# A change to a kernel

A Trainium2 kernel in raw Bass. Each change is traced through the code before it is run; then its result is given, and at the end why.

## The kernel

This version passes the check below. Parts that the changes do not touch are left out, as marked.

~~~python
import math
from contextlib import ExitStack
import concourse.bass as bass
from concourse import mybir
F32 = mybir.dt.float32
ALU = mybir.AluOpType
ACT = mybir.ActivationFunctionType
AX = mybir.AxisListType
P = 128
VECTORS = ['cond_w', 'cond2_w', 'cond_u', 'cond2_u', 'tm_u', 'ln1_g', 'ln1_b', 'ln2_g', 'ln2_b',
           'mu_r', 'mu_k', 'mu_v', 'cm_mu_r', 'cm_mu_k']
SQUARES = ['Wr', 'Wk', 'Wv', 'Wout', 'cWr', 'cWk', 'cWv']
# ... lines 13 to 15 left out
ROUTED_SCALE = 2.5
# ... lines 17 to 20 left out
    def did(self, instruction):
        instruction.then_inc(self.sem, 1)
        self.n += 1
# ... lines 24 to 27 left out
def build(nc, A):
    B, C, T = A['xT'].shape
    K = C // P
    E = A['gateT'].shape[1]
    LAT = A['fc1T'].shape[1]
    KL = LAT // P
    INTER = A['w1T'].shape[2]
    KI = INTER // P
    SH = A['upT'].shape[1]
    KS = SH // P
    TT = T // P
    NT = B * TT
# ... lines 40 to 49 left out
    with ctx:
        limit = 212800 // 4
        arena = ctx.enter_context(nc.sbuf_tensor("arena", [P, limit], F32))
# ... lines 53 to 71 left out
        out_scale = small[:, 4:8]
# ... lines 73 to 85 left out
        H = place(K, T + 1)
# ... lines 87 to 93 left out
        XA = place(2, T)
        XF = place(K, T)
        QF = place(2, T)
        RS, TMP = (place(T) for _ in range(2))
        def q2_again(b, m):
            return SIGS[:, m - 2] if isinstance(b, int) and b == B - 1 and m >= 2 else QF[:, m % 2]
        def qf_loaded(b, m):
            if isinstance(b, int) and b == B - 1 and m >= 2:
                return S[f'last_q2_loaded{m}'], 16, 16
            return S[f'qf_loaded{m % 2}'], 16, 16 * (2 * b + m // 2 + 1)
        def xs_out(b, m):
            return XS[:, b, m] if isinstance(b, int) and b == B - 1 else QF[:, m % 2]
        at_keys = top[0]
        KV = place(2, T)
        EK, EV = (place(T) for _ in range(2))
        EU, EUV = (place(2, T) for _ in range(2))
        F = place(2, 2, T)
        INV = place(T)
        Q2 = place(2, T)
        ZROW = NR[:, 0, 0:LAT]
        ZEROS = 8
        RKV = ((0, 1, 2), (3, 4, 7))
        R2_BANK, K2_BANK, V2_BANK, O_BANK = (3, 4, 7, 0), (1, 2, 3, 4), (7, 0, 1, 2), (3, 4, 7, 3)
        def V(name, k):
            return vec[:, VECTORS.index(name), k:k + 1]
        def bank(n):
            return psum[:, n, :]
        S = {n: sem(n) for n in '''
            params_loaded ones_ready cond_summed cond_ready coeffs_ready
# ... lines 123 to 129 stand in the diff
            r_evac k_evac v_evac o_evac r2_evac k2_evac k2_ready v2_evac
            xf_loaded qf_loaded0 qf_loaded1 last_q2_loaded2 last_q2_loaded3
            xnew_ready xnew_sig xs_ready xs_stored0 xs_stored1
            dve_step act_step sp_settled
            up_loaded down_loaded fg_loaded bias_loaded fg_mm logits_copied rows_copied sig_ready
            selected ranked routed ident_ready slots_zeroed0 slots_zeroed1 zero_ready scattered
            up_mm up_relu up_ready down_mm down_evac w1_loaded w2_loaded
            xg_loaded0 xg_loaded1 xg_loaded2 xg_loaded3 y_stored0 y_stored1 y_stored2 y_stored3
            t1_mm xT_copied m1_mm h_relu h_ready t2_mm hT_copied m2_mm y_copied
            combined yT_mm yT_ready fc2_loaded fc2_mm out_ready out_stored0
            '''.split()}
        w_loaded = {n: sem("loaded_" + n) for n in SQUARES}
        xs_in = [sem(f"xs_in{b}") for b in range(B)]
        gathered = [sem(f"gathered{q}") for q in range(4)]
        def item(i, half, b, k, w, par):
            return dict(i=i, half=half, b=b, k=k, w=w, par=par, prev=None)
        first_items = [item(k, k // 2, 0, k, 0, k % 2) for k in range(K)]
        ORDER = [(1, 0)] + [(0, k) for k in range(K)] + [(1, k) for k in range(1, K)]
        def body_items(b):
            return [item(8 * b + j, 4 * b + j // 2, b - 1 if w else b + 1, k, w, j % 2)
# ... lines 150 to 152 left out
        def view(dram, b):
            return dram[b].rearrange("(k p) t -> p k t", p=P)
# ... lines 155 to 159 left out
        XS = place(B, K, T)
        UPW = place(K, SH)
        DOWNW = place(KS, C)
# ... lines 163 to 168 left out
        FG = place(K, LAT + E)
        BIAS = place(E)
        SC = place(NT, E)
        assert top[0] <= region2 + K * T
        SB, SEL, EQ, PRE, RM, CW = (place(NT, E) for _ in range(6))
# ... lines 174 to 178 left out
        CNT, TOT = (place(NT) for _ in range(2))
# ... lines 180 to 194 left out
        YL = place(KL, T)
        YR = place(NT, LAT)
# ... lines 197 to 199 left out
        HS = place(KS, T)
# ... lines 201 to 204 left out
        IDENT = place(P)
# ... lines 206 to 210 left out
        after = top[0]
# ... lines 212 to 214 left out
        XTB = place(2, 2, KL, P)
        HB = place(2, 2, INTER)
        HTB = place(2, 2, KI, P)
        assert top[0] <= rings_end
        top[0] = after
        def ld(sp, dst, name):
            return sp.dma_start(dst, A[name].rearrange("(k p) d -> p k d", p=P))
        def pair(dram, i):
            return dram[bass.ds(2 * i, 2)].rearrange("c p d -> p c d")
        def xg_load(sp, i, q, h):
            if not (isinstance(i, int) and i < 4):
# ... lines 226 to 232 left out
        def part2_early_sp(sp, bs):
            if 0 in bs:
# ... lines 235 to 237 left out
                sp.dma_start(BIAS, A['bias'].partition_broadcast(P)).then_inc(S['bias_loaded'], 16)
            for q in range(2):
                sp.wait_ge(S[f'xs_stored{q}'], 16 * 2 * (bs[-1] + 1))
            for b in bs:
                sp.dma_start(XS[:, b], view(xs_dram, b)).then_inc(xs_in[b], 16)
# ... lines 243 to 245 left out
        def part2_sp(sp):
# ... lines 247 to 249 left out
            w1 = A['w1T'].rearrange("e (k p) i -> p e k i", p=P)
            w2 = A['w2T'].rearrange("e (k p) i -> p e k i", p=P)
# ... lines 252 to 258 left out
            sp.wait_ge(S['up_mm'], KS * 2)
            load_w1(0)
            sp.wait_ge(S['up_mm'], KS * 3)
# ... lines 262 to 279 left out
            sp.dma_start(XS[:, B - 1], view(xs_dram, B - 1)).then_inc(xs_in[B - 1], 16)
            ld(sp, DOWNW, 'downT').then_inc(S['down_loaded'], 16)
            ld(sp, FC2, 'fc2T').then_inc(S['fc2_loaded'], 16)
            for b in range(B):
                for m in range(K):
                    sp.wait_ge(S['out_ready'], 4 * b + m + 1)
                    sp.dma_start(view(A['out'], b)[:, m, :], XN[:, b, m]).then_inc(S['out_stored0'], 16)
            sp.wait_ge(S['out_stored0'], 16 * B * K)
        def part3_pool(pool):
# ... lines 289 to 307 left out
            for n in range(NT):
                for j in range(TOPK):
                    pool.indirect_dma_start(rows_in, bass.IndirectOffsetOnAxis(ap=POSU[:, n, j:j + 1], axis=0),
# ... lines 311 to 314 left out
            for n in range(NT):
                if n >= 4:
                    pool.wait_ge(S['combined'], n - 3)
                for j in range(TOPK):
                    pool.indirect_dma_start(GB[:, n % 4, j], None, rows_out,
                                            bass.IndirectOffsetOnAxis(ap=POSU[:, n, j:j + 1], axis=0))\
                        .then_inc(gathered[n % 4], 16)
        FG_BANK = [n % 3 if n < 8 else 5 + n % 3 for n in range(NT)]
        def fg_tiles(pe, tiles):
            for n in tiles:
# ... lines 325 to 327 left out
                if tt == 0:
                    pe.wait_ge(*((xs_in[b], 16) if b < B - 1 else (S['xs_ready'], 4 * B)))
                if n == 8:
                    pe.wait_ge(S['v2_evac'], 4 * B)
                if 3 <= n < 8 or n >= 11:
                    pe.wait_ge(S['rows_copied'], n - 2)
                    pe.wait_ge(S['logits_copied'], n - 2)
                for k in range(K):
                    ins = pe.matmul(bank(FG_BANK[n])[:, 0:LAT + E], XS[:, b, k, tt * P:(tt + 1) * P], FG[:, k],
                                    start=(k == 0), stop=(k == K - 1))
                ins.then_inc(S['fg_mm'], 1)
        def logits(act, tiles):
            for n in tiles:
                act.wait_ge(S['fg_mm'], n + 1)
                act.activation(SC[:, n], bank(FG_BANK[n])[:, LAT:LAT + E], ACT.Copy).then_inc(S['logits_copied'], 1)
        def rows(dve, tiles):
            for n in tiles:
                dve.wait_ge(S['logits_copied'], n + 1)
                dve.tensor_copy(XLR[:, n], bank(FG_BANK[n])[:, 0:LAT]).then_inc(S['rows_copied'], 1)
        def part2_pe(pe):
            def product(out, w, x, m, kt):
# ... lines 349 to 355 stand in the diff
                    n = KS * b + m
# ... lines 357 to 363 stand in the diff
                    n = K * b + m
                    if n >= 2:
                        pe.wait_ge(S['down_evac'], n - 1)
                    product(bank(3 + n % 2), DOWNW, [HS[:, k] for k in range(KS)], m, KS).then_inc(S['down_mm'], 1)
            fg_tiles(pe, range(8, NT))
            def ranks():
                pe.wait_ge(S['selected'], 1)
                pe.wait_ge(S['ident_ready'], 2)
# ... lines 372 to 378 stand in the diff
                return [nc.values_load(EBU[0:1, bass.ds(2 * i + c, 1)], engines=(mybir.EngineType.PE,), min_val=0,
                                       max_val=E - 1, skip_runtime_bounds_check_because="the routing caps it")
                        for c in range(2)]
            def t1(i, q, h):
                pe.wait_ge(S[f'xg_loaded{q}'], 16 * h + 16)
                if not (isinstance(i, int) and i < 2):
                    pe.wait_ge(S['xT_copied'], i - 1)
                for c in range(2):
                    for k in range(KL):
                        ins = pe.transpose(bank(q % 2)[:, (c * KL + k) * P:(c * KL + k + 1) * P],
                                           XGB[:, q, c, k * P:(k + 1) * P], IDENT)
                ins.then_inc(S['t1_mm'], 1)
            def m1(i, q, h, e):
                pe.wait_ge(S['xT_copied'], i + 1)
                if not (isinstance(i, int) and i < 2):
                    pe.wait_ge(S['h_relu'], i - 1)
                for c in range(2):
                    for k in range(KL):
                        ins = pe.matmul(bank(2 + q % 2)[:, c * INTER:(c + 1) * INTER], XTB[:, q % 2, c, k],
                                        W1[:, bass.ds(e[c], 1), k].rearrange("p o i -> p (o i)"),
                                        start=(k == 0), stop=(k == KL - 1))
                ins.then_inc(S['m1_mm'], 1)
            def t2(i, q, h):
                pe.wait_ge(S['h_ready'], i + 1)
                if not (isinstance(i, int) and i < 2):
                    pe.wait_ge(S['hT_copied'], i - 1)
                for c in range(2):
                    for k in range(KI):
                        ins = pe.transpose(bank(4 + q % 2)[:, (c * KI + k) * P:(c * KI + k + 1) * P],
                                           HB[:, q % 2, c, k * P:(k + 1) * P], IDENT)
                ins.then_inc(S['t2_mm'], 1)
            def m2(i, q, h, e):
                pe.wait_ge(S['hT_copied'], i + 1)
                if not (isinstance(i, int) and i < 2):
                    pe.wait_ge(S['y_copied'], i - 1)
                for c in range(2):
                    for k in range(KI):
                        ins = pe.matmul(bank(6 + q % 2)[:, c * LAT:(c + 1) * LAT], HTB[:, q % 2, c, k],
                                        W2[:, bass.ds(e[c], 1), k].rearrange("p o i -> p (o i)"),
                                        start=(k == 0), stop=(k == KI - 1))
                ins.then_inc(S['m2_mm'], 1)
# ... lines 420 to 439 left out
            pe.wait_ge(S['up_relu'], KS * 3)
# ... lines 441 to 448 left out
            def latent(b):
                if b == 0:
                    pe.wait_ge(S['fc2_loaded'], 16)
                    pe.wait_ge(S['up_relu'], KS * B)
                for tt in range(TT):
# ... lines 454 to 457 left out
                    for k in range(KL):
                        ins = pe.transpose(bank(5 + k)[:, tt * P:(tt + 1) * P], YR[:, n, k * P:(k + 1) * P], IDENT)
                    ins.then_inc(S['yT_mm'], 1)
# ... lines 461 to 467 left out
            shared(3, lambda: latent(0))
            for b in range(1, B):
                latent(b)
        def part2_act(act, step):
# ... lines 472 to 475 left out
            act.activation(SC, SC, ACT.Sigmoid).then_inc(S['sig_ready'], 1)
            def shared(b):
                for m in range(KS):
                    n = KS * b + m
                    act.wait_ge(S['up_mm'], n + 1)
                    if m == 0 and b:
                        act.wait_ge(S['down_mm'], K * b)
                    act.activation(HS[:, m], bank(n % 3), ACT.Relu).then_inc(S['up_relu'], 1)
                    if m % 2:
                        act.wait_ge(S['up_relu'], n + 1)
                        act.activation(HS[:, m - 1:m + 1], HS[:, m - 1:m + 1], ACT.Square).then_inc(S['up_ready'], 1)
            shared(0)
            shared(1)
            shared(2)
            def relu(i, q, h):
                act.wait_ge(S['m1_mm'], i + 1)
                if not (isinstance(i, int) and i < 2):
# ... lines 493 to 495 left out
            def hT(i, q, h):
                act.wait_ge(S['t2_mm'], i + 1)
                if not (isinstance(i, int) and i < 2):
# ... lines 499 to 501 left out
            def result(i, q, h):
                act.wait_ge(S['m2_mm'], i + 1)
                if not (isinstance(i, int) and i < 4):
# ... lines 505 to 525 left out
            shared(3)
        def part2_dve(dve, step):
            def did(ins):
                step.did(ins)
                step.wait()
            rows(dve, range(8, NT))
# ... lines 532 to 544 left out
            did(dve.tensor_tensor(SB, SC, bias, ALU.add))
            groups = SB.rearrange("p n (g e) -> p (n g) e", g=G)
            for j in range(NT * G):
                ins = dve.max(M8[:, j], groups[:, j])
            did(ins)
# ... lines 550 to 556 left out
            did(dve.tensor_tensor(RK, RK, RE, ALU.add))
            did(dve.tensor_reduce(GM, RK, AX.X, ALU.add))
            did(dve.tensor_scalar(GM, GM, float(TOPG), None, ALU.is_lt))
            did(dve.tensor_scalar(OFF, GM, 1e30, -1e30, ALU.mult, ALU.add))
            spread = lambda v: v.rearrange("p n (g o) -> p (n g) o", o=1).to_broadcast([P, NT * G, EG])
            did(dve.tensor_tensor(groups, groups, spread(GM), ALU.mult))
            did(dve.tensor_tensor(groups, groups, spread(OFF), ALU.add))
            for n in range(NT):
                ins = dve.max(T8[:, n], SB[:, n])
            did(ins)
            eighth = T8[:, :, TOPK - 1:TOPK].to_broadcast([P, NT, E])
            dve.tensor_tensor(SEL, SB, eighth, ALU.is_gt)
            did(dve.tensor_tensor(EQ, SB, eighth, ALU.is_equal))
            dve.tensor_reduce(CNT, SEL, AX.X, ALU.add)
            flat = lambda v: v.rearrange("p n e -> p (n e)")
            did(dve.tensor_tensor_scan(flat(PRE), flat(RM), flat(EQ), 0.0, ALU.mult, ALU.add))
            did(dve.tensor_scalar(CNT, CNT, -1.0, float(TOPK), ALU.mult, ALU.add))
            over = lambda v: v.rearrange("p (n o) -> p n o", o=1).to_broadcast([P, NT, E])
            did(dve.tensor_tensor(PRE, PRE, over(CNT), ALU.is_le))
            did(dve.tensor_tensor(EQ, EQ, PRE, ALU.mult))
# ... lines 577 to 587 stand in the diff
            total = INC[:, :, NT - 1:NT].to_broadcast([P, E, NT])
            ramp = JCOL.rearrange("p (o j) -> p o j", o=1).to_broadcast([P, E, NT])
            dve.wait_ge(S['ident_ready'], 2)
            did(dve.tensor_tensor(PRE.rearrange("p n e -> p (n e)").rearrange("p (e n) -> p e n", n=NT), total, ramp, ALU.is_gt))
            did(dve.tensor_reduce(NBK, PRE.rearrange("p n e -> p (n e)").rearrange("p (e n) -> p e n", n=NT), AX.X, ALU.add))
            did(dve.tensor_tensor_scan(ENDB, MANY[:, 0:2].rearrange("p a n -> p (a n)"), NBK, 0.0, ALU.mult, ALU.add))
            did(dve.tensor_tensor(START, ENDB, NBK, ALU.subtract))
            did(dve.tensor_scalar(START, START, float(P), 1.0, ALU.mult, ALU.add))
            did(dve.tensor_tensor(INC, INC, COL, ALU.subtract))
            did(dve.tensor_tensor(INC, INC, START.rearrange("p (e o) -> p e o", o=1).to_broadcast([P, E, NT]), ALU.add))
            did(dve.tensor_tensor(SB, bank(5).rearrange("p (n e) -> p n e", n=NT), INC.rearrange("p e n -> p n e"), ALU.add))
            did(dve.tensor_tensor(SB, SB, SEL, ALU.mult))
            for n in range(NT):
                ins = dve.max(T8[:, n], SB[:, n])
# ... lines 602 to 607 stand in the diff
            did(dve.tensor_tensor(EQ3, EQ3, CW.rearrange("p n (o e) -> p n o e", o=1).to_broadcast([P, NT, TOPK, E]), ALU.mult))
            did(dve.tensor_reduce(W8, EQ3, AX.X, ALU.add))
            ends = ENDB.rearrange("p (o e) -> p o e", o=1).to_broadcast([P, NB, E])
            did(dve.tensor_tensor(EBL, ends, ICOL.rearrange("p (i o) -> p i o", o=1).to_broadcast([P, NB, E]), ALU.is_le))
            did(dve.tensor_reduce(EBF, EBL, AX.X, ALU.add))
            dve.tensor_scalar(EBU, EBF, float(E - 1), None, ALU.min).then_inc(S['routed'], 1)
            down(dve, 1)
            down(dve, 2)
            def xT(i, q, h):
                dve.wait_ge(S['t1_mm'], i + 1)
                if not (isinstance(i, int) and i < 2):
                    dve.wait_ge(S['m1_mm'], i - 1)
                dve.tensor_copy(XTB[:, q % 2].rearrange("p c k s -> p (c k s)"), bank(q % 2)).then_inc(S['xT_copied'], 1)
            def hidden(i, q, h):
                dve.wait_ge(S['h_relu'], i + 1)
                dve.tensor_tensor(HB[:, q % 2], HB[:, q % 2], HB[:, q % 2], ALU.mult).then_inc(S['h_ready'], 1)
            def four(h, last):
                for q in range(4):
                    if not (last and q > 1):
                        xT(4 * h + q + 2, (q + 2) % 4, h + (q + 2) // 4)
                    if not (last and q > 2):
                        hidden(4 * h + q + 1, (q + 1) % 4, h + (q + 1) // 4)
            xT(0, 0, 0)
            xT(1, 1, 0)
# ... lines 632 to 648 left out
            def out(b):
# ... lines 650 to 652 left out
                for k in range(KL):
                    ins = dve.tensor_copy(YL[:, k], bank(5 + k))
                ins.then_inc(S['yT_ready'], 1)
# ... lines 656 to 674 left out
            dve.tensor_tensor(XN[:, b, m], XN[:, b, m], bank(3 + n % 2), ALU.add).then_inc(S['down_evac'], 1)
        def down(dve, b):
            for m in range(K):
                down_tile(dve, b, m)
        block = ctx.enter_context(nc.Block())
        @block.sync
        def _(sp):
            sp.dma_start(vec, A['vectors'].rearrange("p (v k) -> p v k", k=K)).then_inc(S['params_loaded'], 16)
            sp.dma_start(condT, A['condT']).then_inc(S['params_loaded'], 16)
            def settle():
                sp.sem_inc(S['sp_settled'], 1)
            def load_key(it):
                par = it['par']
                if not (isinstance(it['i'], int) and it['i'] < 2):
                    sp.wait_ge(S['euv_ready'], it['i'] - 1)
                settle()
                sp.dma_start(KV[:, par], view(A['fT'], it['b'])[:, it['k'], :]).then_inc(S[f'k_loaded{par}'], 16)
            def store_q2(it):
                ring = it['k'] % 2
                sp.wait_ge(S['fin_done'], it['i'] + 1)
# ... lines 695 to 701 stand in the diff
            def load_x_again(b):
                sp.dma_start(XF, view(A['xT'], b)).then_inc(S['xf_loaded'], 16)
            def load_final(b, m):
                if m == 0:
                    sp.wait_ge(S['q2_stored0'], 16 * (2 * b + 2))
                    sp.wait_ge(S['q2_stored1'], 16 * (2 * b + 2))
                    settle()
                if isinstance(b, int) and b == B - 1 and m >= 2:
                    sp.wait_ge(S['gates_ready'], 4 * B)
                elif m >= 2:
                    sp.wait_ge(S[f'xs_stored{m % 2}'], 16 * (2 * b + m // 2))
                settle()
                sp.dma_start(q2_again(b, m), view(q2_dram, b)[:, m, :]).then_inc(*qf_loaded(b, m)[:2])
            def store_xs(b, m):
                sp.wait_ge(S['xs_ready'], 4 * b + m + 1)
                settle()
                sp.dma_start(view(xs_dram, b)[:, m, :], xs_out(b, m)).then_inc(S[f'xs_stored{m % 2}'], 16)
            def final(b):
                for m in range(K):
                    store_xs(b, m)
                    if m + 2 < K and not (isinstance(b, int) and b == B - 1):
# ... lines 723 to 733 left out
            def iteration(b, prev, nxt, items, following):
                for n, it in enumerate(items):
# ... lines 736 to 743 left out
                    if nxt and n == 1:
                        load_x(b + 1, 0)
                        load_x(b + 1, 1)
                    if nxt and prev and n == 5:
                        load_x(b + 1, 2)
                        load_x(b + 1, 3)
                    if not nxt and n == K:
                        load_x_again(b - 1)
                        load_final(b - 1, 0)
                        load_final(b - 1, 1)
                if prev:
                    store_q2(items[-1])
                else:
                    load_x(b + 1, 2)
                    load_x(b + 1, 3)
                if not nxt:
                    part2_early_sp(sp, range(B - 2))
                elif prev:
                    load_x_again(b - 1)
                    load_final(b - 1, 0)
                    load_final(b - 1, 1)
                if prev:
                    final(b - 1)
            for it in first_items[:2]:
                load_key(it)
            for n in SQUARES[:3]:
                sp.dma_start(W[n], A[n].rearrange("(k p) d -> p k d", p=P)).then_inc(w_loaded[n], 16)
# ... lines 771 to 782 stand in the diff
            iteration(B - 1, True, False, last_items, None)
            load_x_again(B - 1)
            for m in range(K):
                load_final(B - 1, m)
            part2_early_sp(sp, range(B - 2, B - 1))
            final(B - 1)
            part2_sp(sp)
        @block.gpsimd
        def _(pool):
            def mid(it):
                i, par = it['i'], it['par']
                pool.wait_ge(S['keys_exp'], i + 1)
                if not (isinstance(i, int) and i < 2):
                    pool.wait_ge(S['num_ready'], i - 1)
                pool.tensor_tensor(EV, EK, KV[:, par], ALU.mult).then_inc(S['ev_ready'], 1)
                pool.tensor_tensor(EUV[:, par], EU[:, par], KV[:, par], ALU.mult).then_inc(S['euv_ready'], 1)
            def post(it):
                i, par = it['i'], it['par']
                pool.wait_ge(S['bwd_done'], i + 1)
                pool.wait_ge(S['euv_ready'], i + 1)
# ... lines 803 to 807 left out
            def gate_product(b, m):
                pool.wait_ge(S['k_evac'], 4 * b + m + 1)
                if m == 0 and not (isinstance(b, int) and b == 0):
# ... lines 811 to 831 left out
        def _(act):
            step = Steps(act, S['act_step'])
# ... lines 834 to 839 left out
            act.activation(tf, bank(7)[:, 0:B], ACT.Sigmoid).then_inc(S['cond_ready'], 1)
# ... lines 841 to 848 left out
                act.wait_ge(S['scaled_by_inv'], i)
                step.did(act.activation(INV, F[:, par, 1], ACT.Ln))
                step.wait()
                act.activation(INV, INV, ACT.Exp, scale=-1.0).then_inc(S['inv_ready'], 1)
            def slot(it, nx):
                if nx is not None:
                    pre(nx)
                post(it)
            def gates(b, m):
                act.wait_ge(S['gates_ready'], 4 * b + m)
                act.wait_ge(S['r_mm'], 4 * b + m + 1)
                act.activation(SRt, bank(RKV[m % 2][0]), ACT.Sigmoid).then_inc(S['r_evac'], 1)
                act.wait_ge(S['k_mm'], 4 * b + m + 1)
                act.activation(SKt, bank(RKV[m % 2][1]), ACT.Sigmoid, bias=tmu[:, m:m + 1]).then_inc(S['k_evac'], 1)
            def square(which, b):
                act.wait_ge(S[f'z{which}_ready'], b + 1)
                if which == 2:
                    for q in range(2):
                        act.wait_ge(S[f'slots_zeroed{q}'], 16 * ZEROS // 2)
                dst = MR if which == 1 else NR
                act.activation(dst, H[:, :, 1:T + 1], ACT.Square).then_inc(S[f'sq{which}_ready'], 1)
            def rsqrt(which, b):
                act.wait_ge(S[f'var{which}_done'], b + 1)
                step.did(act.activation(RS, bank(6), ACT.Ln, bias=eps_col))
                step.wait()
                act.activation(RS, RS, ACT.Exp, scale=-0.5).then_inc(S[f'rs{which}_ready'], 1)
            def affine(which, b):
                act.wait_ge(S[f'norm{which}_ready'], b + 1)
                for k in range(K):
# ... lines 878 to 886 stand in the diff
                act.activation(R2S[:, m], bank(R2_BANK[m]), ACT.Sigmoid).then_inc(S['r2_evac'], 1)
            def key2(b, m):
                act.wait_ge(S['k2_mm'], 4 * b + m + 1)
                act.activation(K2S[:, m], bank(K2_BANK[m]), ACT.Relu).then_inc(S['k2_evac'], 1)
                if m % 2:
                    act.wait_ge(S['k2_evac'], 4 * b + m + 1)
                    act.activation(K2S[:, m - 1:m + 1], K2S[:, m - 1:m + 1], ACT.Square).then_inc(S['k2_ready'], 1)
            def sig_new(b):
                for m in range(K):
                    act.wait_ge(S['xnew_ready'], 4 * b + m + 1)
                    if m >= 2:
# ... lines 898 to 906 stand in the diff
                act.preload_act_table_set("natural_log_exp_and_others")
            def iteration(b, nxt):
                items = body_items(b) if nxt else last_items
                nexts = items[1:] + [body_items(b + 1)[0] if nxt else None]
                gates(b, 0)
                square(2, b - 1)
                ln_exp()
                slot(items[0], nexts[0])
                gates(b, 1)
                ln_exp()
                rsqrt(2, b - 1)
                affine(2, b - 1)
                slot(items[1], nexts[1])
                gates(b, 2)
                gates(b, 3)
                if nxt:
                    sig_x(b + 1, (0, 1))
                ln_exp()
                slot(items[2], nexts[2])
                slot(items[3], nexts[3])
                slot(items[4], nexts[4])
                for m in range(K):
                    receptance2(b - 1, m)
                if nxt:
                    sig_x(b + 1, (2, 3))
                key2(b - 1, 0)
                key2(b - 1, 1)
                ln_exp()
                slot(items[5], nexts[5])
                key2(b - 1, 2)
                key2(b - 1, 3)
                if nxt:
                    square(1, b + 1)
                slot(items[6], nexts[6])
                slot(items[7], nexts[7])
                if nxt:
                    rsqrt(1, b + 1)
                    affine(1, b + 1)
                sig_new(b - 1)
            ln_exp()
# ... lines 947 to 952 stand in the diff
                if n in (1, 3):
                    gates(0, n // 2)
                    ln_exp()
                slot(items[n], items[n + 1])
            gates(0, 2)
            sig_x(1, (0, 1))
            gates(0, 3)
            sig_x(1, (2, 3))
            ln_exp()
            square(1, 1)
            rsqrt(1, 1)
            affine(1, 1)
            base, one = step.n, 8 + 2
            with act.Fori(1, B - 1) as b:
                step.rebase(base + one * (b - 1))
                iteration(b, True)
                assert step.n == one, step.n
            step.rebase(base + one * (B - 2))
            iteration(B - 1, False)
            logits(act, range(0, 2))
# ... lines 973 to 985 left out
        def _(dve):
# ... lines 987 to 997 left out
            step.did(dve.tensor_scalar(out_scale, tf, -0.2, -0.8, ALU.mult, ALU.add))
# ... lines 999 to 1007 left out
            def dcol(it):
                return decay[:, it['w'], it['k'], bass.ds(it['b'], 1)]
            def xn(b, m):
                return XN[:, bass.ds(b, 1), m].rearrange("p o t -> p (o t)")
            def xn_all(b):
                return XN[:, bass.ds(b, 1)].rearrange("p o k t -> p (o k) t")
# ... lines 1014 to 1020 left out
            def fwd(it):
                i, par = it['i'], it['par']
                dve.wait_ge(S['ev_ready'], i + 1)
                if not (isinstance(i, int) and i < 2):
# ... lines 1025 to 1031 left out
            def bwd(it):
# ... lines 1033 to 1035 left out
                for n in range(2):
                    ins = dve.tensor_tensor_scan(F[:, par, n, ::-1], d, F[:, par, n, ::-1],
                                                 ini[:, par, n:n + 1], ALU.mult, ALU.add)
                ins.then_inc(S['bwd_done'], 1)
# ... lines 1040 to 1043 left out
            def fin(it):
                i, k, par = it['i'], it['k'], it['par']
                dve.wait_ge(S['scaled_by_inv'], i + 1)
                if it['w'] and (k >= 2 or isinstance(it['b'], int) and it['b'] == B - 1):
                    dve.wait_ge(S[f'q2_stored{k % 2}'], 16 * (2 * it['b'] + k // 2))
                dst = Q2[:, k % 2] if it['w'] else xn(it['b'], k)
                dve.scalar_tensor_tensor(dst, F[:, par, 1], 2.0, F[:, par, 0], ALU.subtract, ALU.mult)\
                   .then_inc(S['fin_done'], 1)
            def slot(it):
                fwd(it)
                if it['next'] is not None:
                    clip(it['next'])
                dve.wait_ge(S['fwd_done'], it['i'] + 1)
                step.did(dve.tensor_scalar(F[:, it['par']], F[:, it['par']], rest[:, it['w'], it['k'], bass.ds(it['b'], 1)],
                                           None, ALU.mult))
                if it['prev'] is not None:
                    fin(it['prev'])
                bwd(it)
            def product(b, m):
                dve.wait_ge(S['gates_ready'], 4 * b + m + 1)
                dve.wait_ge(S['v_mm'], 4 * b + m + 1)
                dve.tensor_tensor(PROD[:, m], PROD[:, m], bank(RKV[m % 2][2]), ALU.mult).then_inc(S['v_evac'], 1)
            def y_stage(b, ks=range(K)):
                for k in ks:
# ... lines 1068 to 1074 stand in the diff
                dve.wait_ge(S['o_mm'], 4 * b + m + 1)
                dve.tensor_tensor(xn(b, m), xn(b, m), bank(O_BANK[m]), ALU.add).then_inc(S['o_evac'], 1)
            def center(which, b):
                dve.wait_ge(S[f'mean{which}_done'], b + 1)
                mean = psum[:, 5:6, :].to_broadcast([P, K, T])
                dve.tensor_tensor(H[:, :, 1:T + 1], xn_all(b), mean, ALU.subtract).then_inc(S[f'z{which}_ready'], 1)
            def normalise(which, b):
                dve.wait_ge(S[f'rs{which}_ready'], b + 1)
                step.did(dve.scalar_tensor_tensor(TMP, bank(6), eps_col, RS, ALU.add, ALU.mult))
                step.wait()
                step.did(dve.tensor_tensor(TMP, TMP, RS, ALU.mult))
                step.wait()
                step.did(dve.tensor_scalar(TMP, TMP, -0.5, 1.5, ALU.mult, ALU.add))
                step.wait()
                step.did(dve.tensor_tensor(RS, RS, TMP, ALU.mult))
                step.wait()
                rs = RS.rearrange("p (o t) -> p o t", o=1).to_broadcast([P, K, T])
                dve.tensor_tensor(H[:, :, 1:T + 1], H[:, :, 1:T + 1], rs, ALU.mult)\
                   .then_inc(S[f'norm{which}_ready'], 1)
            def mixes(which, b, between=lambda n: None):
                dve.wait_ge(S[f'h{which}_ready'], b + 1)
                names, outs = ((['mu_r', 'mu_k', 'mu_v'], [MR, MK, MV]) if which == 1 else
# ... lines 1097 to 1100 left out
                for n, (name, out) in enumerate(zip(names, outs)):
                    for k in range(K):
                        ins = dve.scalar_tensor_tensor(out[:, k], diff[:, k], V(name, k), H[:, k, 0:T],
                                                       ALU.mult, ALU.add)
                    ins.then_inc(S[f'mix{which}_ready'], 1)
                    between(n)
# ... lines 1107 to 1110 left out
            def x_new(b, m):
                dve.wait_ge(S['v2_evac'], 4 * b + m + 1)
                step.did(dve.tensor_tensor(xn(b, m), xn(b, m), R2S[:, m], ALU.add))
                dve.wait_ge(S['xf_loaded'], 16 * (b + 1))
                step.wait()
                dve.tensor_tensor(xn(b, m), xn(b, m), XF[:, m], ALU.add).then_inc(S['xnew_ready'], 1)
            def x_side(b, m):
# ... lines 1118 to 1120 left out
                dve.scalar_tensor_tensor(xs_out(b, m), (TMP, RS)[m % 2], out_scale[:, bass.ds(b, 1)], q2_again(b, m),
                                         ALU.mult, ALU.mult).then_inc(S['xs_ready'], 1)
# ... lines 1123 to 1125 left out
            def x_sides(b, ms):
                for m in ms:
                    x_side(b, m)
# ... lines 1129 to 1133 left out
            def iteration(b, nxt):
                items = chain(body_items(b) if nxt else last_items, body_items(b + 1)[0] if nxt else None)
                center(2, b - 1)
# ... lines 1137 to 1146 left out
                slot(items[4])
                if nxt:
                    fin(items[4])
                    items[5]['prev'] = None
                    y_stage(b + 1)
                slot(items[5])
                if nxt:
                    center(1, b + 1)
                slot(items[6])
                slot(items[7])
                if nxt:
                    normalise(1, b + 1)
                fin(items[7])
                for m in range(K):
                    final_a(b - 1, m)
                if nxt:
                    mixes(1, b + 1, between=lambda n: residual(b, n) if n < 2 else None)
                else:
                    residual(b, 0)
                    residual(b, 1)
# ... lines 1167 to 1173 stand in the diff
                slot(it)
            fin(first_items[-1])
            y_stage(0)
            center(1, 0)
            normalise(1, 0)
            mixes(1, 0)
            items = chain(second_items, body_items(1)[0])
            slot(items[0])
            product(0, 0)
            slot(items[1])
            slot(items[2])
            product(0, 1)
            slot(items[3])
            fin(items[3])
            product(0, 2)
            y_stage(1, (0, 1))
            product(0, 3)
            y_stage(1, (2, 3))
            center(1, 1)
            normalise(1, 1)
            mixes(1, 1, between=lambda n: residual(0, n) if n < 2 else None)
            residual(0, 2)
            residual(0, 3)
            base, one = step.n, 8 * 3 + 2 * 4 + 2 + K
            with dve.Fori(1, B - 1) as b:
                step.rebase(base + one * (b - 1))
                iteration(b, True)
# ... lines 1201 to 1208 stand in the diff
            rows(dve, range(6, 8))
            for m in range(K):
                final_a(B - 1, m)
            x_new_all(B - 1)
            x_sides(B - 1, range(K))
            part2_dve(dve, step)
        @block.tensor
        def _(pe):
            def product(out, w, x, m, kt, done):
                for k in range(kt):
                    ins = pe.matmul(out, w[:, k, m * P:(m + 1) * P], x[:, k], start=(k == 0), stop=(k == kt - 1))
                ins.then_inc(done, 1)
            pe.wait_ge(S['ones_ready'], 1)
            pe.wait_ge(S['params_loaded'], 32)
            pe.matmul(bank(7)[:, 0:B], ones, condT, start=True, stop=True).then_inc(S['cond_summed'], 1)
            pe.wait_ge(S['ones_ready'], 2)
            def xn(b):
                return XN[:, bass.ds(b, 1)].rearrange("p o k t -> p (o k) t")
            def mean(which, b):
                src = xn(b)
                if not isinstance(b, int):
                    pe.wait_ge(S['y_tile' if which == 1 else 'o_evac'], 4 * b + 4)
                for k in range(K):
                    if isinstance(b, int):
                        pe.wait_ge(S['y_tile' if which == 1 else 'o_evac'], 4 * b + k + 1)
                    ins = pe.matmul(bank(5), ones, src[:, k], start=(k == 0), stop=(k == K - 1))
                ins.then_inc(S[f'mean{which}_done'], 1)
            def var(which, b):
                src = MR if which == 1 else NR
                pe.wait_ge(S[f'sq{which}_ready'], b + 1)
                for k in range(K):
                    ins = pe.matmul(bank(6), ones, src[:, k], start=(k == 0), stop=(k == K - 1))
                ins.then_inc(S[f'var{which}_done'], 1)
            def rkv(b, m):
                later = not (isinstance(b, int) and b == 0)
                if later and m == 1:
                    pe.wait_ge(S['o_evac'], 4 * b)
                for n, (name, src, done, evac) in enumerate((('Wr', MR, 'r_mm', 'r_evac'), ('Wk', MK, 'k_mm', 'k_evac'),
                                                             ('Wv', MV, 'v_mm', 'v_evac'))):
                    if isinstance(b, int) and b == 0 and m == 0:
# ... lines 1249 to 1254 left out
            def o_proj(b):
                pe.wait_ge(S['v_evac'], 4 * b + 4)
                if isinstance(b, int) and b == 0:
                    pe.wait_ge(w_loaded['Wout'], 16)
                for m in range(K):
                    if not (isinstance(b, int) and b == 0):
# ... lines 1261 to 1267 left out
            def r2(b):
                pe.wait_ge(S['mix2_ready'], 2 * b + 1)
                if not (isinstance(b, int) and b == B - 1):
                    pe.wait_ge(S['r_evac'], 4 * b + 8)
                    pe.wait_ge(S['k_evac'], 4 * b + 8)
                if isinstance(b, int) and b == 0:
                    for n in ('cWr', 'cWk', 'cWv'):
                        pe.wait_ge(w_loaded[n], 16)
                for m in range(K):
                    if m == 2 and not (isinstance(b, int) and b == B - 1):
                        pe.wait_ge(S['v_evac'], 4 * b + 8)
                    if m == 3 and isinstance(b, int) and b == B - 1:
# ... lines 1280 to 1293 left out
            def iteration(b, prev, nxt):
# ... lines 1295 to 1305 left out
                if nxt:
# ... lines 1307 to 1310 left out
                if nxt:
# ... lines 1312 to 1331 left out
def kernel(**inputs):
# ... lines 1333 to 1340 left out
    arrays = {
        'xT': f['x'].transpose(0, 2, 1), 'fT': f['fside_BxSxS_0'].transpose(0, 2, 1), 'condT': f['cond_512'].T,
# ... lines 1343 to 1358 left out
~~~

## The check

Each version is built for the chip and then run in the instruction-level simulator with its race detector on. The run must end, and the outputs must be finite and agree with the reference within bounds. A version can fail by a data race, a semaphore race, a deadlock, NaN or inf, wrong values, a read of memory that it has not written, or a refusal by the build. The simulator fills memory that was never written with NaN and refuses most reads of bytes that still belong to an earlier tile.

## Change 1, to the kernel above

~~~diff
--- before.py
+++ after.py
@@ -123,7 +123,7 @@
             keys_clipped keys_exp ev_ready euv_ready fwd_done bwd_done den_ready num_ready inv_ready scaled_by_inv fin_done
             gates_ready
             q2_stored0 q2_stored1 k_loaded0 k_loaded1
-            xa_loaded0 xa_loaded1 sigx_ready y_ready y_tile
+            first_x_loaded xa_loaded0 xa_loaded1 sigx_ready y_ready y_tile
             z1_ready sq1_ready mean1_done var1_done rs1_ready norm1_ready h1_ready mix1_ready
             z2_ready sq2_ready mean2_done var2_done rs2_ready norm2_ready h2_ready mix2_ready
             r_mm k_mm v_mm o_mm r2_mm k2_mm v2_mm
@@ -349,7 +349,7 @@
                 for k in range(kt):
                     ins = pe.matmul(out, w[:, k, m * P:(m + 1) * P], x[k], start=(k == 0), stop=(k == kt - 1))
                 return ins
-            def shared(b, between=lambda: None):
+            def shared(b, between=lambda: None, after=KS - 1):
                 pe.wait_ge(S['up_loaded'], 16 if b < 3 else 32)
                 pe.wait_ge(xs_in[b], 16)
                 for m in range(KS):
@@ -357,7 +357,8 @@
                     if n >= 3:
                         pe.wait_ge(S['up_relu'], n - 2)
                     product(bank(n % 3), UPW, [XS[:, b, k] for k in range(K)], m, K).then_inc(S['up_mm'], 1)
-                between()
+                    if m == after:
+                        between()
                 pe.wait_ge(S['up_ready'], KS // 2 * (b + 1))
                 pe.wait_ge(S['down_loaded'], 16 if b < 3 else 32)
                 for m in range(K):
@@ -372,7 +373,7 @@
                 pe.matmul(bank(5), STRICT, SEL.rearrange("p n e -> p (n e)"), start=True, stop=True)
                 pe.matmul(bank(6), ones, SEL.rearrange("p n e -> p (n e)"), start=True, stop=True)\
                   .then_inc(S['ranked'], 1)
-            shared(0, ranks)
+            shared(0, ranks, 5)
             shared(1)
             shared(2)
             def experts(i):
@@ -577,11 +578,6 @@
             ins = dve.tensor_tensor(SEL, SEL, EQ, ALU.add)
             ins.then_inc(S['selected'], 1)
             dve.wait_ge(S['selected'], 1)
-            did(dve.tensor_tensor(CW, SEL, SC, ALU.mult))
-            did(dve.tensor_reduce(TOT, CW, AX.X, ALU.add))
-            did(dve.reciprocal(TOT, TOT))
-            did(dve.tensor_scalar(TOT, TOT, ROUTED_SCALE, None, ALU.mult))
-            did(dve.tensor_tensor(CW, CW, over(TOT), ALU.mult))
             dve.wait_ge(S['ranked'], 1)
             did(dve.tensor_scalar(COL, bank(6).rearrange("p (n e) -> p e n", n=NT), float(C), None, ALU.mult))
             did(dve.tensor_tensor_scan(flat(INC), flat(RM2), flat(COL), 0.0, ALU.mult, ALU.add))
@@ -602,6 +598,11 @@
             did(ins)
             dve.tensor_scalar(POSU, T8, -1.0, None, ALU.add).then_inc(S['routed'], 1)
             down(dve, 0)
+            did(dve.tensor_tensor(CW, SEL, SC, ALU.mult))
+            did(dve.tensor_reduce(TOT, CW, AX.X, ALU.add))
+            did(dve.reciprocal(TOT, TOT))
+            did(dve.tensor_scalar(TOT, TOT, ROUTED_SCALE, None, ALU.mult))
+            did(dve.tensor_tensor(CW, CW, over(TOT), ALU.mult))
             slot_rows = SB.rearrange("p n (o e) -> p n o e", o=1).to_broadcast([P, NT, TOPK, E])
             eight = T8.rearrange("p n (j o) -> p n j o", o=1).to_broadcast([P, NT, TOPK, E])
             did(dve.tensor_tensor(EQ3, slot_rows, eight, ALU.is_equal))
@@ -695,7 +696,7 @@
                 settle()
                 sp.dma_start(view(q2_dram, it['b'])[:, it['k'], :], Q2[:, ring]).then_inc(S[f'q2_stored{ring}'], 16)
             def load_x(b, k):
-                if not (isinstance(b, int) and b == 0 and k < 2):
+                if not (isinstance(b, int) and b == 1 and k < 2):
                     sp.wait_ge(S['y_tile'], 4 * b + k - 1)
                 settle()
                 sp.dma_start(XA[:, k % 2], view(A['xT'], b)[:, k, :]).then_inc(S[f'xa_loaded{k % 2}'], 16)
@@ -771,12 +772,9 @@
             for it in first_items[2:]:
                 load_key(it)
             load_key(second_items[0])
-            load_x(0, 0)
-            load_x(0, 1)
+            sp.dma_start(XF, view(A['xT'], 0)).then_inc(S['first_x_loaded'], 16)
             for n in SQUARES[3:]:
                 sp.dma_start(W[n], A[n].rearrange("(k p) d -> p k d", p=P)).then_inc(w_loaded[n], 16)
-            load_x(0, 2)
-            load_x(0, 3)
             iteration(0, False, True, second_items, body_items(1)[0])
             with sp.Fori(1, B - 1) as b:
                 iteration(b, True, True, body_items(b), body_items(b + 1)[0])
@@ -878,9 +876,14 @@
                     ins = act.activation(H[:, k, 1:T + 1], H[:, k, 1:T + 1], ACT.Identity,
                                          scale=V(f'ln{which}_g', k), bias=V(f'ln{which}_b', k))
                 ins.then_inc(S[f'h{which}_ready'], 1)
+            def sig_first_x():
+                act.wait_ge(S['first_x_loaded'], 16)
+                for k in range(K):
+                    ins = act.activation(XF[:, k], XF[:, k], ACT.Sigmoid)
+                    ins.then_inc(S['sigx_ready'], 1)
             def sig_x(b, ks=range(K)):
                 for k in ks:
-                    act.wait_ge(S[f'xa_loaded{k % 2}'], 16 * (2 * b + k // 2 + 1))
+                    act.wait_ge(S[f'xa_loaded{k % 2}'], 16 * (2 * (b - 1) + k // 2 + 1))
                     act.activation(XA[:, k % 2], XA[:, k % 2], ACT.Sigmoid).then_inc(S['sigx_ready'], 1)
             def receptance2(b, m):
                 act.wait_ge(S['r2_mm'], 4 * b + m + 1)
@@ -898,9 +901,7 @@
                         act.wait_ge(S['xs_ready'], 4 * b + m - 1)
                     act.activation((TMP, RS)[m % 2], XN[:, bass.ds(b, 1), m].rearrange("p o t -> p (o t)"), ACT.Sigmoid).then_inc(S['xnew_sig'], 1)
             def front(b):
-                sig_x(b)
                 square(1, b)
-                ln_exp()
                 rsqrt(1, b)
                 affine(1, b)
             def ln_exp():
@@ -947,6 +948,9 @@
             pre(first_items[0])
             for it, nx in zip(first_items, first_items[1:] + [second_items[0]]):
                 slot(it, nx)
+                if it['k'] == 1:
+                    sig_first_x()
+                    ln_exp()
             front(0)
             items = second_items + [body_items(1)[0]]
             for n in range(K):
@@ -1068,7 +1072,8 @@
                     dve.wait_ge(S['sigx_ready'], 4 * b + k + 1)
                     if k == 0:
                         dve.wait_ge(S['fin_done'], K if isinstance(b, int) and b == 0 else 8 * b - 3)
-                    ins = dve.scalar_tensor_tensor(xn(b, k), XA[:, k % 2], out_scale[:, bass.ds(b, 1)], xn(b, k),
+                    sig = XF[:, k] if isinstance(b, int) and b == 0 else XA[:, k % 2]
+                    ins = dve.scalar_tensor_tensor(xn(b, k), sig, out_scale[:, bass.ds(b, 1)], xn(b, k),
                                                    ALU.mult, ALU.mult)
                     ins.then_inc(S['y_tile'], 1)
             def residual(b, m):
@@ -1167,7 +1172,11 @@
                 residual(b, 2)
                 residual(b, 3)
                 x_new_all(b - 1)
-                x_sides(b - 1, range(K))
+                x_sides(b - 1, (0, 1))
+                if not nxt:
+                    center(2, b)
+                    rows(dve, range(0, 4))
+                x_sides(b - 1, (2, 3))
             chain(first_items, second_items[0])
             clip(first_items[0])
             for it in first_items:
@@ -1201,8 +1210,6 @@
                 assert step.n == one, (step.n, one)
             step.rebase(base + one * (B - 2))
             iteration(B - 1, False)
-            center(2, B - 1)
-            rows(dve, range(0, 4))
             normalise(2, B - 1)
             rows(dve, range(4, 6))
             mixes(2, B - 1)
~~~

### Trace

1. The diff, hunk by hunk:
- semaphore `first_x_loaded` is new;
- `shared` on the tensor queue gains `after`, and `between()` runs once `m == after`;
- `ranks` (banks 5 and 6) now runs after `m == 5` of `shared(0)`;
- the five `CW`/`TOT` steps on the vector queue move behind `down(dve, 0)`;
- `load_x` exempts `b == 1, k < 2` instead of `b == 0`;
- x of batch 0 goes to `XF` in one DMA, replacing four `load_x(0, k)`;
- `sig_first_x` is new, and `sig_x` counts `2 * (b - 1)`;
- `front` loses `sig_x` and `ln_exp`;
- `sig_first_x` and `ln_exp` run after the first-item slot with `k == 1`;
- `y_stage(0)` reads `XF`;
- in the last iteration `center(2, b)` and `rows(0..3)` move between `x_sides (0, 1)` and `x_sides (2, 3)`.

2. `first_x_loaded`: is it met, and only once? One DMA adds 16 and ACT waits for 16. All four slices of `XF` are written by that DMA before `act.activation(XF[:, k], XF[:, k], ACT.Sigmoid)`. Each activation adds 1 to `sigx_ready`, giving 4. `y_stage(0)` waits for `4 * b + k + 1` = 1..4, and batch 1 then waits for 5..8. The counts agree.

3. Could ACT's earlier wait deadlock? On SP the `XF` DMA follows `load_key(second_items[0])`. That is item 4, so `euv_ready >= 3`, which comes from `mid` of item 2. `mid` of item 2 needs `keys_exp >= 3` and `num_ready >= 1`. ACT's `slot(it, nx)` runs `pre(nx)` first, so the slot for k = 1 issues `pre` of item 2, then `post` of item 1, and only then `sig_first_x`. `load_key` of item 3 needs `euv_ready >= 2`. Nothing printed on this path needs ACT's slot for k = 2. The pool's outer loop is left out, but `mid(2)` depends only on a `post` of earlier items. No cycle appears.

4. Is `XF` overwritten too soon? `load_x_again(0)` has no wait of its own and runs in SP's iteration 1. Before it, iteration 0's `else` branch runs `load_x(1, 2)`, which waits for `y_tile >= 4 + 2 - 1` = 5. The count 4 means all of `y_stage(0)` completed, so the reads of `XF` are finished. `y_stage(0)` itself waited for ACT's writes. The load is ordered.

5. `XA` ring. `load_x(1, 0)` and `load_x(1, 1)` are the first writers of their slots, so they need no wait. `load_x(1, 2)` waits for 5 and `load_x(1, 3)` for 6, the readers of (1, 0) and (1, 1). In the loop with b = 1, `load_x(2, 0)` waits for 7 and reuses the slot of (1, 2). `sig_x(1, k)` waits for 16, 16, 32, 32; `sig_x(2, 0)` for 48. Each `xa_loaded` semaphore has received two loads per batch from batch 1 on, so the values match.

6. Activation tables. `sig_first_x` selects a sigmoid set, and `ln_exp()` follows before the next slot. `front(0)` then begins with Square and the Ln of `rsqrt`, with the log/exp set still preloaded. The removed `ln_exp` is not missed. Neither added call touches `step`.

7. `ranks` at `m == 5`. It waits for `selected`, which the vector queue raises after `sig_ready`; ACT raises that before its `shared(0)`. Banks 5 and 6 are not the up banks 0..2 or the down banks 3 and 4. The call happens only if KS exceeds 5; SH is not printed, so that stays unknown. No fault rests on it.

8. `CW` move. Its inputs `SEL` and `SC` are not written in the printed steps between, and `over` is defined before. `did` waits after each step. The first reader of `CW` is the `EQ3` multiply, still later. The removed steps carried no cross-engine wait; `selected` and `ranked` waits remain. The placement lines around `COL` and `INC` are left out.

9. `center(2, b)` moved. It needs `mean2_done >= B`, and PE's mean needs `o_evac` from `residual(b, 0..3)`. Those residuals precede it. The moved `rows(0..3)` need four logits. ACT gets to `logits(act, range(0, 2))` after `sig_new(B - 2)`, whose m = 3 waits for `xs_ready >= 4(B - 2) + 2`; `x_sides (0, 1)` supplies that. Tiles 0..3 draw on early loads of XS, which already had to precede `final(B - 2)` on SP. No hang is shown.

10. What did the old order protect? `x_side(b, m)` reads `(TMP, RS)[m % 2]`, so `x_side(B - 2, 3)` reads `RS`, holding the sigmoid that `sig_new(B - 2)` wrote. The next ACT writer of `RS` is `rsqrt(2, B - 1)`: `act.activation(RS, bank(6), ACT.Ln, bias=eps_col)`. Its wait is `var2_done >= B`. PE's `var` waits for `sq2_ready >= B`; `square` waits for `z2_ready >= B` and the zeroing DMAs; `z2_ready` comes from `center(2, B - 1)`.

Before the change `center` was issued on the vector queue after all four `x_side`s, so this chain held `rsqrt` behind the read. Now `center` comes before `x_side(B - 2, 2)` and `(B - 2, 3)`. The chain can complete without them.

11. Does another wait cover it? `sig_new` reaches only `xs_ready >= 4(B - 2) + 2`, while `x_side(B - 2, 3)` gives `4(B - 2) + 4`. Logits wait for `fg_mm`. Tiles up to 6 need at most `rows_copied >= 4`, supplied by `rows(0..3)`, also before `x_sides (2, 3)`. Tile 7 needs `rows_copied >= 5`, and `rows(4, 6)` runs only after `normalise(2, B - 1)`, which waits for `rs2_ready` from this very `rsqrt`. So no later tile can order it. The call site, ACT lines 973 to 985, is left out; no printed wait closes the gap.

12. Can it overlap in time? `x_side(B - 2, 3)` also depends on `load_final(B - 2, 3)`, which waits for an `xs_stored1` DMA and then loads by DMA. The Trainium skill puts a DMA's fixed cost near 2 µs. Meanwhile ACT and PE can run square, variance and `rsqrt`. The engines are independent and synchronise only through semaphores, as the Trainium skill states, so the sigmoid in `RS` may be replaced under the reader.

13. Weighing: the load, semaphore counts and table moves close. The fault is the write-after-read on `RS` between ACT's `rsqrt(2, B - 1)` and the vector engine's `x_side(B - 2, 3)`. Wrong values could follow, but the race detector should report the unordered pair first. The forecast is a data race; the reservation is the unprinted ACT tail.

Verdict before the run: it fails with a data race (chance of passing: 10 in 100).

### Result

The version failed with a data race.

~~~text
RaceCondition: Single-core race (core 0)
WRITE(arena) without proper synchronization with prior op READ(arena) which is DVE instruction #589, but this WRITE is only synchronized with DVE instructions through #584.
Prior Instruction I-3776 : DVE TensorScalarPtr wait:S[qf_loaded1]>=96 out=[dt.float32@arena_set+43880:[[53200, 128], [1, 512]]] in=[dt.float32@arena_set+44392:[[53200, 128], [1, 512]], dt.float32@arena_set+190:[[53200, 128], [1, 1]], dt.float32@arena_set+43880:[[53200, 128], [1, 512]]] op0=AluOpType.mult reverse0=False op1=AluOpType.mult reverse1=False apply_transpose=False is_tensor_scalar_addr=False is_scalar_tensor_tensor=True is_tensor_tensor_scan=False negate_second_output=False  update:S[xs_ready]++1
Current Instruction I-2234 : ACT Activation wait:S[var2_done]>=4 out=[dt.float32@arena_set+44392:[[53200, 128], [1, 512]]] in=[dt.float32@banks_set+3072:[[4096, 128], [1, 512]], dt.float32@arena_set+196:[[53200, 128], [1, 1]], 1, 0] func=ActivationFunctionType.Ln  update:S[act_step]++1
~~~

## Trying a fix

Step 10 found it. DVE #589 is `x_side(B - 2, 3)`: `qf_loaded1` at 96 gives b = 2, B = 4; arena+44392 is `RS`. I-2234 is ACT's `rsqrt(2, 3)`, ordered only through #584. It needs a wait for `xs_ready` at 12; rows 2 and 3 move behind that count.

~~~diff
--- before.py
+++ after.py
@@ -868,4 +868,6 @@
             def rsqrt(which, b):
                 act.wait_ge(S[f'var{which}_done'], b + 1)
+                if which == 2 and isinstance(b, int) and b == B - 1:
+                    act.wait_ge(S['xs_ready'], 4 * b)
                 step.did(act.activation(RS, bank(6), ACT.Ln, bias=eps_col))
                 step.wait()
@@ -1176,6 +1178,8 @@
                 if not nxt:
                     center(2, b)
-                    rows(dve, range(0, 4))
+                    rows(dve, range(0, 2))
                 x_sides(b - 1, (2, 3))
+                if not nxt:
+                    rows(dve, range(2, 4))
             chain(first_items, second_items[0])
             clip(first_items[0])
~~~

The new wait counts all four `x_side`s of batch B - 2, so `RS` is free. No cycle shows: `logits(act, range(0, 2))` directly follows ACT's last iteration, so rows 0 and 1 do not need `rsqrt`, and rows 2 and 3 no longer stand before the counted increments. What remains is a second fault hidden so far: the late `CW` steps read `SC` and `SEL`, whose space left-out lines may reuse, and `ranks` needs KS above 5. A pass is more likely. Chance of passing: 70 in 100.

The patched version passed the check.

The run confirms that the added wait on `xs_ready` orders the write to `RS` behind its reader, in the simulator; the patched version was not run on a chip. The patch cures the fault. Moving rows 2 and 3 was a guard against ACT's left-out tail, was not tested alone and is not proven necessary: it gives up their place ahead of `x_sides(b - 1, (2, 3))`, a small part of the change.

## Why change 1 failed

Before the change, `center(2, B - 1)` followed all four `x_side` calls on the vector queue, so its `z2_ready`, through `square` and `var`, also put ACT's write behind the read. The Trainium skill gives the rule: engines synchronise only through semaphores. The wait for `xs_ready` is a real ordering. A chip would be exposed too, since an early write replaces the sigmoid; not run.

The trace in hindsight. The forecast was right. Step 10 decided it, with the lost order through `center`. Step 11 tested the other waits: `sig_new` at m = 3 stops at 4 * 2 + 2 = 10, and tile 7 needs `rows_copied` 5, which lies behind this `rsqrt`.

Steps 7, 8 and 11 left doubts on left-out lines: KS, the placement of `COL` and `INC`, and the ACT tail. The message shows that the tail held no wait that ordered this pair. The patched version keeps the early `ranks` and the moved `CW` steps and passed, so in the simulator `ranks` was reached and the move did no damage. Step 12's timing was an estimate; the message shows only that order was missing.

To carry over. When an instruction that signals another engine is moved ahead of readers on its own queue, list what its semaphore implicitly protected, and check that the next writer of each buffer they read is still ordered after them, by another chain of waits or an explicit drain.
